# A change to a kernel

A Trainium2 kernel in raw Bass. Each change is traced through the code before it is run; then its result is given, and at the end why.

## The inputs

From the reference program:

~~~python
kernel_name = 'mk_conv_preact_d4_conv_nchw128_4a3cc7'
~~~

The reference program's inputs, by name, type and shape:

~~~text
x: float32 [8, 128, 64, 64]
L0_conv_conv_w: float32 [64, 64, 3, 3]
L0_conv_conv_b: float32 [64]
L0_conv_expand_w: float32 [64, 128]
L0_conv_concat_w: float32 [128, 64]
L0_conv_concat_b: float32 [64]
L0_conv_ln_g: float32 [64]
L0_conv_ln_b: float32 [64]
L0_conv_in_w: float32 [64, 256]
L0_conv_in_b: float32 [256]
L0_conv_conv1d_w: float32 [3, 128]
L0_conv_conv1d_b: float32 [128]
L0_conv_xproj_w: float32 [128, 36]
L0_conv_dt_w: float32 [4, 128]
L0_conv_dt_b: float32 [128]
L0_conv_A_log: float32 [128, 16]
L0_conv_D_ssm: float32 [128]
L0_conv_out_w: float32 [128, 64]
L0_conv_out_b: float32 [64]
L1_conv_w_down: float32 [128, 128, 9]
L1_conv_w_up: float32 [128, 128, 9]
L1_conv_w_right: float32 [128, 128, 9]
L1_conv_w_left: float32 [128, 128, 9]
L2_conv_w1: float32 [128, 128, 5, 1]
L2_conv_w3: float32 [128, 1, 3, 1]
L2_conv_w4: float32 [128, 3, 1, 8]
L3_conv_offset_w: float32 [27, 128, 3, 3]
L3_conv_offset_b: float32 [27]
L3_conv_dcn_w: float32 [128, 128, 3, 3]
L3_conv_dcn_b: float32 [128]
L3_conv_gamma: float32 [128]
L3_conv_beta: float32 [128]
~~~

## The kernel

This version passes the check below. Parts that the changes do not touch are left out, as marked.

~~~python
from contextlib import ExitStack
import concourse.bass as bass
import numpy as np
from concourse import mybir
F32 = mybir.dt.float32
F32R = mybir.dt.float32r
U32 = mybir.dt.uint32
ALU = mybir.AluOpType
ACT = mybir.ActivationFunctionType
AX_X = mybir.AxisListType.X
P = 128
B, H, W = 8, 64, 64
HW = H * W
CH = 512
NCH = HW // CH
ROWS = CH // W
HALF = 64
NS = 16
PADH, PADW = 3, 2
HP, WP = H + 2 * PADH, W + 2 * PADW
# ... lines 21 to 24 left out
def after(eng, sem, k, lag=0):
    eng.wait_ge(sem, k + (1 + CREDIT - lag))
def apart(eng, passed):
    eng.sem_inc(passed, 1)
def host_constants():
# ... lines 30 to 41 left out
    base = np.zeros((P, 2, NCH, TAPS, 4), np.float32)
    for t in range(HW // P):
# ... lines 44 to 47 left out
def group_norm_scales(nc, ctx_outer, G, summed=False):
    with ExitStack() as ctx:
# ... lines 50 to 55 left out
        (s_step, s_ps, s_std), done = G.gn_sems, G.gn_done
        S = done * (B + 8)
        G.gn_done += 1
        with nc.Block() as block:
            @block.vector
            def _(dve):
                if summed:
                    for half in (4, 2, 1):
                        if half < 4:
                            dve.wait_ge(s_step, S + 3 - half)
                        x = G.sums[:].rearrange("p b a c -> p (b a) c")
                        nc.vector.tensor_tensor(x[:, :, 0:half], x[:, :, 0:half], x[:, :, half:2 * half], ALU.add).then_inc(s_step, 1)
                    dve.wait_ge(s_step, S + 3)
                    nc.vector.tensor_scalar(moments[:].rearrange("p a b -> p b a"), G.sums[:, :, :, 0], 1.0 / HW, None,
                                            ALU.mult).then_inc(s_step, B)
                else:
                    for b in range(B):
                        nc.vector.bn_aggr(mv[:, b, :], G.stats[:, b, :, :].rearrange("p c s -> p (c s)")).then_inc(s_step, 1)
                    dve.wait_ge(s_step, S + B)
                    nc.vector.tensor_copy(moments[:, 0, :], mv[:, :, 0]).then_inc(s_step, 1)
                    nc.vector.tensor_tensor(var[:], mv[:, :, 0], mv[:, :, 0], ALU.mult).then_inc(s_step, 1)
                    dve.wait_ge(s_step, S + B + 2)
                    nc.vector.tensor_tensor(moments[:, 1, :], mv[:, :, 1], var[:], ALU.add).then_inc(s_step, 1)
                dve.wait_ge(s_ps, done + 1)
                nc.vector.tensor_copy(mean[:], ps[:]).then_inc(s_step, 1)
                dve.wait_ge(s_step, S + B + 4)
                nc.vector.tensor_tensor(var[:], mean[:, 0, :], mean[:, 0, :], ALU.mult).then_inc(s_step, 1)
                dve.wait_ge(s_step, S + B + 5)
                nc.vector.tensor_tensor(mean[:, 1, :], mean[:, 1, :], var[:], ALU.subtract).then_inc(s_step, 1)
                dve.wait_ge(s_std, done + 1)
                nc.vector.reciprocal(G.rstd[:], mv[:, :, 0]).then_inc(s_step, 1)
                dve.wait_ge(s_step, S + B + 7)
                nc.vector.scalar_tensor_tensor(G.shift[:], mean[:, 0, :], -1.0, G.rstd[:], ALU.mult, ALU.mult).then_inc(s_step, 1)
                dve.wait_ge(s_step, S + B + 8)
            @block.tensor
            def _(pe):
                pe.wait_ge(s_step, S + B + 3)
# ... lines 93 to 95 left out
            def _(act):
                act.wait_ge(s_step, S + B + 6)
                nc.scalar.activation(mv[:, :, 0], mean[:, 1, :], ACT.Sqrt, bias=G.eps5[:, 0:1]).then_inc(s_std, 1)
def layer1(nc, G, outer, x1_dram):
    NG, NI, LINES = 2, G.NI, H - 1
# ... lines 101 to 103 left out
    with ExitStack() as ctx:
        def sb(name, shape, dt=F32):
            return ctx.enter_context(nc.sbuf_tensor(name, shape, dt))
        def sem(name):
            return ctx.enter_context(nc.semaphore(name))
# ... lines 109 to 121 left out
        s_conv = [sem(f"p_conv{s}") for s in range(NG)]
        s_half = [sem(f"p_half_copied{s}") for s in range(NG)]
        s_sum = [sem(f"p_sum{s}") for s in range(NG)]
# ... lines 125 to 128 left out
        XV = G.X[:].rearrange("p b (h w) -> p b h w", h=H)
        first_x1 = G.ring[:, 0:HW // (4 * P), :].rearrange("p r e -> p (r e)").rearrange("p (h w) -> p h w", h=H)
# ... lines 131 to 136 left out
        with nc.Block() as block:
            @block.sync
            def _(sp):
                sp.dma_start(raw[:], G.d[names[0]]).then_inc(s_raw, 16)
                for b in range(NI, B):
                    sp.dma_start(G.X[:, b, 0:HALFWAY * W], x1_dram[:, b * HW:b * HW + HALFWAY * W]).then_inc(G.x_landed[b], 16)
                for b in range(G.KEEP, B):
                    sp.dma_start(G.X[:, b, HALFWAY * W:HW], x1_dram[:, b * HW + HALFWAY * W:(b + 1) * HW]).then_inc(s_late, 16)
                weights2.load(sp)
                sp.dma_start(first_x1[:].rearrange("p h w -> p (h w)"), x1_dram[:, 0:HW]).then_inc(G.first_x1_landed, 16)
# ... lines 147 to 150 left out
            def _(pool):
# ... lines 152 to 154 left out
                clear = G.ring[0:W + 1, HW // (4 * P):, :]
# ... lines 156 to 164 left out
            def _(act):
                def split(d):
                    if d >= 2:
                        for s in range(NG):
                            act.wait_ge(s_conv[s], LINES * (d - 1))
# ... lines 170 to 173 left out
                def copy_half(d, t, s):
                    act.wait_ge(s_conv[s], t + LINES * d)
                    act.activation(sums[s][:], ps[s][:, 1, :, :], ACT.Copy).then_inc(s_half[s], 1)
                def normalise(s, first, n):
                    for b in range(NI * s, NI * s + NI):
                        x = XV[:, b, bass.ds(first, n), :].rearrange("p h w -> p (h w)")
                        act.activation(x, x, ACT.Identity, bias=G.shift[:, b:b + 1],
                                       scale=G.rstd[:, b:b + 1]).then_inc(s_norm[s], 1)
# ... lines 182 to 212 left out
            def _(pe):
                for d in range(4):
                    pe.wait_ge(s_wlo, d + 1)
                    with pe.Fori(1, H) as t:
                        for s in range(NG):
# ... lines 218 to 227 left out
                            mm.then_inc(s_conv[s], 1)
            @block.vector
            def _(dve):
# ... lines 231 to 234 left out
                def add_first_x1(t):
                    dve.wait_ge(s_lo[0], t + (1 + H * 3))
                    x = line(3, 0, t)[:, 0, :]
                    dve.tensor_tensor(x, x, first_x1[:, :, t * -1 + (H - 1)], ALU.add).then_inc(s_added, 1)
                for d in range(4):
# ... lines 240 to 243 left out
                    with dve.Fori(1, H) as t:
                        for s in range(NG):
                            dve.wait_ge(s_half[s], t + LINES * d)
                            dve.tensor_tensor(sums[s][:], ps[s][:, 0, :, :], sums[s][:], ALU.add).then_inc(s_sum[s], 1)
                            if d == 0:
                                dve.wait_ge(s_norm[s], t * NI)
                            dve.wait_ge(s_sum[s], t + LINES * d)
                            inflow = sums[s][:].rearrange("p w i -> p i w")
                            dve.scalar_tensor_tensor(hi[s], inflow, 0.0, line(d, s, t), ALU.max, ALU.add).then_inc(s_hi[s], 1)
                            dve.scalar_tensor_tensor(line(d, s, t), inflow, 0.0, line(d, s, t), ALU.max,
                                                     ALU.add).then_inc(s_new[s], 1)
# ... lines 255 to 262 left out
class Layer2Weights:
    def __init__(self, nc, G, outer, ctx):
        def sb(where, name, shape):
            return where.enter_context(nc.sbuf_tensor(name, shape, F32))
        self.G = G
        G.w7, G.edge, G.w4 = sb(outer, "l2_w7", [P, K7, P]), sb(outer, "l2_edge", [P, 4, P]), sb(outer, "l2_w4", [P, GT, P])
# ... lines 269 to 272 left out
    def load(self, sp):
        d = self.G.d
        sp.dma_start(self.w1[:], d["l2_w1"]).then_inc(self.landed, 16)
        sp.dma_start(self.w3[:].rearrange("p a o -> p (a o)"), d["l2_w3"].to_broadcast([P, K3 * P])).then_inc(self.landed, 16)
        sp.dma_start(self.w4g[:], d["l2_w4"]).then_inc(self.landed, 16)
    def make(self, pool):
# ... lines 279 to 286 left out
        for j in range(K7):
            first = True
            for a in range(K3):
                if 0 <= j - a < K1:
                    dst = w7[:, j, :] if first else tmp[:]
                    done(pool.tensor_tensor(dst, w1[:, j - a, :], w3[:, a, :], ALU.mult))
                    if not first:
                        done(pool.tensor_tensor(w7[:, j, :], w7[:, j, :], tmp[:], ALU.add))
                    first = False
        for e, (a, b1) in enumerate([(0, 3), (0, 4), (2, 0), (2, 1)]):
            done(pool.tensor_tensor(tmp[:], w1[:, b1, :], w3[:, a, :], ALU.mult))
            done(pool.tensor_scalar(edge[:, e, :], tmp[:], -1.0, None, ALU.mult))
# ... lines 299 to 301 left out
def load_images_and_weights(nc, G, T, x_dram, clear):
    with ExitStack() as ctx:
        def sb(name, shape, dt=F32):
            return ctx.enter_context(nc.sbuf_tensor(name, shape, dt))
# ... lines 306 to 321 left out
        with nc.Block() as block:
# ... lines 323 to 334 left out
            def _(sp):
                sp.dma_start(G.small[:], G.d["small"]).then_inc(s_ld, 16)
                for b in range(4):
                    sp.dma_start(G.X[:, b, :], x_dram[b]).then_inc(G.x_landed[b], 16)
# ... lines 339 to 353 left out
                for b in range(4, B):
                    sp.dma_start(G.X[:, b, :], x_dram[b]).then_inc(G.x_landed[b], 16)
# ... lines 356 to 374 left out
            def _(dve):
                def statistics(first, last):
                    for b in range(first, last):
                        dve.wait_ge(G.x_landed[b], 16)
                        for c in range(NCH):
                            nc.vector.bn_stats(G.stats[:, b, c, :], G.X[:, b, c * CH:(c + 1) * CH]).then_inc(s_st, 1)
# ... lines 381 to 391 left out
                dve.tensor_tensor(T.in_b[:], T.in_b[:], ps[:, 4, 0:2], ALU.add).then_inc(s_v, 1)
                dve.tensor_scalar(inw[:], in_raw[:, 0:P], ln_g, None, ALU.mult).then_inc(s_v, 1)
                dve.tensor_scalar(T.inz[:], in_raw[:, P:2 * P], ln_g, None, ALU.mult).then_inc(s_v, 1)
                dve.wait_ge(s_v, 7)
                dve.scalar_tensor_tensor(T.scan_b[:, 0:1], c1w[:, 2:3], T.in_b[:, 0:1], T.conv1d_b[:], ALU.mult, ALU.add).then_inc(s_v, 1)
                dve.wait_ge(s_v, 9)
                dve.scalar_tensor_tensor(T.scan_b[:, 1:2], c1w[:, 1:2], T.in_b[:, 0:1], T.scan_b[:, 0:1], ALU.mult, ALU.add).then_inc(s_v, 1)
                dve.wait_ge(s_v, 10)
                dve.scalar_tensor_tensor(T.scan_b[:, 2:3], c1w[:, 0:1], T.in_b[:, 0:1], T.scan_b[:, 1:2], ALU.mult, ALU.add).then_inc(s_v, 1)
                for k in range(3):
                    dve.tensor_tensor(T.scan_in[:, k, :], inw[:], c1row[:, k * P:(k + 1) * P], ALU.mult).then_inc(s_v, 1)
                dve.tensor_scalar(T.D[:], d_ssm, 1.0, None, ALU.mult).then_inc(s_v, 1)
# ... lines 404 to 407 left out
                dve.tensor_tensor(T.fin_b[0:HALF, :], T.fin_b[0:HALF, :], out_b[0:HALF, :], ALU.add).then_inc(s_v, 1)
                dve.wait_ge(s_exp, 1)
                dve.tensor_scalar(T.A[:], T.A[:], -1.0, None, ALU.mult).then_inc(s_v, 1)
# ... lines 411 to 414 left out
        with nc.Block() as block:
            @block.sync
            def _(sp):
                for half in (0, HALF):
                    sp.dma_start(T.scale_hw[half:half + HALF, :], G.rstd[HALF:P, :]).then_inc(s_hw, 16)
                    sp.dma_start(T.shift_hw[half:half + HALF, :], G.shift[HALF:P, :]).then_inc(s_hw, 16)
                sp.wait_ge(s_hw, 64)
def layer0(nc, G, x_dram, x1_dram, c_dram):
# ... lines 423 to 427 left out
    with ExitStack() as ctx:
        def sb(name, shape, dt=F32):
            return ctx.enter_context(nc.sbuf_tensor(name, shape, dt))
# ... lines 431 to 445 left out
        xb = sb("m_xb", [P, 2, ROWS + 2, W])
        xn = sb("m_xn", [P, 2, ROWS + 2, W + 2])
# ... lines 448 to 462 left out
        load_images_and_weights(nc, G, T, x_dram, (xn[:].rearrange("p a h w -> p (a h w)"), xb[:].rearrange("p a h w -> p (a h w)"),
                                                   xnc[:].rearrange("p a f -> p (a f)")))
        XF = G.X[:].rearrange("p b f -> p (b f)")
        def slots(first, n):
            return XF[:, first * HW:first * HW + n * CH].rearrange("p (n t) -> p n t", t=CH)
# ... lines 468 to 476 left out
        def sem(name):
            q = ctx.enter_context(nc.semaphore("m_" + name))
            credited.append(q)
            return q
# ... lines 481 to 484 left out
        s.dterm, s.y, s.out, s.fin, s.add = (sem(n) for n in ("dterm", "y", "out", "fin", "add"))
        s.B, s.dA, s.U, s.S, s.HC, s.sum = (sem(n) for n in ("B", "dA", "U", "S", "HC", "sum"))
        s.norm, s.xn, s.c_out = sem("norm"), sem("xn"), sem("c_out")
# ... lines 488 to 496 left out
        PE_AT = {0: ["tap 0"], 1: ["tap 1"], 2: ["tap 2", "gate input"], 5: ["project B, C", "project dt"], 8: ["centre"],
# ... lines 498 to 507 left out
        def front_pe(g, b, c, what):
# ... lines 509 to 527 left out
            if what == "gate input":
# ... lines 529 to 538 left out
        def front_act(g, b, c, what):
            act, par = nc.scalar, c % 2
            if what == "norm":
# ... lines 542 to 544 left out
                def tokens(part, first, last):
                    return act.activation(xnc[part, c % 4, first:last], xa[part, par, first:last], ACT.Identity,
                                          bias=G.shift[part, bass.ds(b, 1)], scale=G.rstd[part, bass.ds(b, 1)])
# ... lines 548 to 558 left out
            if what == "pad":
# ... lines 560 to 562 left out
                def rows(part, first, last):
                    return act.activation(xn[part, par, first:last, 1:1 + W], xb[part, par, first:last, :], ACT.Identity,
                                          bias=T.shift_hw[part, bass.ds(b, 1)], scale=T.scale_hw[part, bass.ds(b, 1)])
                if c == 0:
                    act.activation(xn[HALF:P, par, 0, :], T.zero[HALF:P, :], ACT.Copy)
                    rows(slice(0, HALF), 0, ROWS)
                    rows(slice(HALF, P), 1, ROWS + 2).then_inc(s.xn, 1)
                elif c == NCH - 1:
                    act.activation(xn[HALF:P, par, ROWS + 1, :], T.zero[HALF:P, :], ACT.Copy)
                    rows(slice(0, P), 0, ROWS + 1).then_inc(s.xn, 1)
                else:
                    rows(slice(0, P), 0, ROWS + 2).then_inc(s.xn, 1)
            if what == "centre":
                after(act, s.p1, g)
                after(act, s.u, g, 1)
                act.activation(tc[:], pf[0][:], ACT.Identity, bias=T.centred_b[:, 0:1])
                act.activation(sq[:], pf[0][:], ACT.Square, bias=T.centred_b[:, 0:1]).then_inc(s.sq, 1)
            if what == "deviation":
                after(act, s.var, g)
                act.activation(sq[:], pf[1][:], ACT.Ln, bias=G.eps5[:, 0:1]).then_inc(s.lnv, 1)
                after(act, s.lnv, g)
                act.activation(pf[1][:], sq[:], ACT.Exp, scale=-0.5).then_inc(s.rstd, 1)
            if what == "silu":
# ... lines 586 to 588 left out
                if c == 0:
                    act.activation(xc[:, par, 0:1], pf[0][:, 0:1], ACT.Silu, bias=T.scan_b[:, 0:1])
                    act.activation(xc[:, par, 1:2], pf[0][:, 1:2], ACT.Silu, bias=T.scan_b[:, 1:2])
                first = 2 if c == 0 else 0
                act.activation(xc[:, par, first:CH], pf[0][:, first:CH], ACT.Silu, bias=T.scan_b[:, 2:3]).then_inc(s.xc, 1)
                after(act, s.z, g)
                after(act, s.out, g, 4)
                act.activation(sz[:, c % 4, :], pf[1][:], ACT.Silu, bias=T.in_b[:, 1:2]).then_inc(s.sz, 1)
                act.preload_act_table_set("natural_log_exp_and_others")
            if what == "dt argument":
                after(act, s.dtp, g)
                after(act, s.r3, g, 1)
                act.activation(ea[:], pf[1][:], ACT.Abs, bias=T.dt_b[:, 0:1]).then_inc(s.abs, 1)
                after(act, s.dtx, g, 2)
                act.activation(dt[:, par, :], pf[1][:], ACT.Relu, bias=T.dt_b[:, 0:1]).then_inc(s.xb, 1)
                after(act, s.abs, g)
                act.activation(ea[:], ea[:], ACT.Exp, scale=-1.0).then_inc(s.e, 1)
# ... lines 606 to 612 left out
            if what == "log":
                after(act, s.e, g)
                after(act, s.dt, g, 1)
                act.activation(rest[:], ea[:], ACT.Identity, bias=T.one[:, 0:1]).then_inc(s.one, 1)
                after(act, s.one, g)
                act.activation(ln[:], rest[:], ACT.Ln).then_inc(s.ln, 1)
                act.activation(rest[:], rest[:], ACT.Identity, bias=T.minus[:, 0:1]).then_inc(s.r1, 1)
        def front_pool(g, b, c, what):
# ... lines 621 to 627 left out
            if what == "softplus":
# ... lines 629 to 632 left out
                pool.tensor_tensor(rest[:], rest[:], ln[:], ALU.add).then_inc(s.r3, 1)
            if what == "dt":
                after(pool, s.r3, g)
                after(pool, s.xb, g)
                pool.tensor_tensor(dt[:, par, :], dt[:, par, :], rest[:], ALU.add).then_inc(s.dt, 1)
            if what == "dt * x":
# ... lines 639 to 641 left out
                pool.tensor_tensor(dtx[:, par, :], dt[:, par, :], xc[:, par, :], ALU.mult).then_inc(s.dtx, 1)
        def front_dve(g, b, c, what):
            dve, par = nc.vector, c % 2
            if what == "normalise":
# ... lines 646 to 649 left out
                dve.tensor_tensor(un[:, par, 2:2 + CH], tc[:], pf[1][:], ALU.mult).then_inc(s.u, 1)
        def program(eng, at, chunk, front, finish, before=lambda: None):
# ... lines 652 to 673 left out
        with nc.Block() as block:
            @block.sync
            def _(sp):
# ... lines 677 to 684 left out
                def x_hw(g, b, c):
                    after(sp, s.xn, g, 2)
                    top, bottom = int(c == 0), int(c == NCH - 1)
                    first, last = c * ROWS - 1 + top, (c + 1) * ROWS + 1 - bottom
                    apart(sp, s.passed)
                    sp.dma_start(xb[HALF:P, c % 2, top:ROWS + 2 - bottom, :].rearrange("p h w -> p (h w)"),
                                 x_dram[bass.ds(b, 1), HALF:P, first * W:last * W]
                                 .rearrange("o p f -> p (o f)")).then_inc(s.xbl[c % 2], 16)
                    sp.dma_start(xb[0:HALF, c % 2, 0:ROWS, :].rearrange("p h w -> p (h w)"),
# ... lines 694 to 698 left out
                def store(g, c):
                    after(sp, s.add, g)
# ... lines 701 to 712 left out
                def reload(b):
                    apart(sp, s.passed)
                    sp.dma_start(G.X[:, bass.ds(b, 1), :].rearrange("p o f -> p (o f)"),
                                 x1_dram[:, bass.ds(b * HW, HW)]).then_inc(G.x_landed[b], 16)
# ... lines 717 to 752 left out
                after(sp, s.sum, NS * G_LAST + NS - 1)
                after(sp, s.dA, NS * B * NCH + LEAD - 1)
                for b in range(KEEP, G.NI):
                    sp.dma_start(G.X[:, b, 0:HW // 2], x1_dram[:, b * HW:b * HW + HW // 2]).then_inc(G.x_landed[b], 16)
# ... lines 757 to 762 left out
            def _(pe):
                def sum_state(g, n):
# ... lines 765 to 767 left out
                    pe.matmul(pY[:], G.ident, hc[:, n % NHC, :], start=False, stop=(n == NS - 1),
                              skip_group_check=True).then_inc(s.sum, 1)
# ... lines 770 to 778 left out
                def taps(g, c):
# ... lines 780 to 782 left out
                    after(pe, s.xn, g)
                    for k in range(2):
                        yield pe.matmul(out, T.low[HALF:P, k, :], xn[HALF:P, c % 2, 2:2 + ROWS, 2 * k:2 * k + W],
                                        start=False, stop=False)
                    for k in range(3):
                        yield pe.matmul(out, T.pairs[:, k, :], xn[:, c % 2, 0:ROWS, k:k + W], start=False, stop=False)
# ... lines 789 to 811 left out
            def _(act):
                after(act, s.border, 0)
                def direct_term(g, c):
                    after(act, s.y, g, 1)
                    act.activation(pY[:], xc[:, c % 2, :], ACT.Copy, scale=T.D[:, 0:1]).then_inc(s.dterm, 1)
                def result(g, b, c):
                    after(act, s.out, g)
                    after(act, s.squares, 2 * g, 1)
                    act.activation(fin[:], pO[:], ACT.Relu, bias=T.fin_b[:, 0:1]).then_inc(s.fin, 1)
                def decay(g, n, par):
# ... lines 822 to 825 left out
                    act.activation(dA[:, n % NDA, :], dt[:, par, :], ACT.Exp, scale=T.A[:, n:n + 1]).then_inc(s.dA, 1)
                def statistics(g, b, c):
                    after(act, s.add, g)
# ... lines 829 to 853 left out
            def _(pool):
                def weigh(g, n):
# ... lines 856 to 859 left out
                    after(pool, s.sum, m, NHC)
                    pool.tensor_tensor(hc[:, n % NHC, :], h[:, n, :], Cb[:, n, :], ALU.mult).then_inc(s.HC, 1)
                def result(g, b, c):
                    pool.wait_ge(s.res[c % 2], 8 * g + (16 - 8 * (c % 2)))
                    after(pool, s.fin, g)
                    pool.tensor_tensor(res[:, c % 2, :], res[:, c % 2, :], fin[:], ALU.add).then_inc(s.add, 1)
# ... lines 866 to 873 left out
            def _(dve):
                def gated(g, c):
                    after(dve, s.sum, NS * g + NS - 1)
                    after(dve, s.sz, g)
                    dve.tensor_tensor(sz[:, c % 4, :], pY[:], sz[:, c % 4, :], ALU.mult).then_inc(s.y, 1)
                def chunk(g, b, c, prev, parts_ahead):
                    def product(n):
# ... lines 881 to 884 left out
                        dve.tensor_tensor(pB[:, n % NB, :], dtx[:, c % 2, :], pB[:, n % NB, :], ALU.mult).then_inc(s.U, 1)
                    product(0)
                    for n in range(NS):
# ... lines 888 to 894 left out
                        dve.tensor_tensor_scan(h[:, n, :], dA[:, n % NDA, :], pB[:, n % NB, :],
                                               T.zero[:, 0:1] if c == 0 else h[:, n, CH - 1:CH],
                                               ALU.mult, ALU.add).then_inc(s.S, 1)
# ... lines 898 to 903 left out
def layers2_and_3(nc, G, x1_dram, x3_dram, out):
    E = W + 1
    NT = CH // P
    NG = TAPS * NT
    DEEP = 3
    BEHIND = 2
    RING, ring = DEEP * NT, G.ring
# ... lines 911 to 915 left out
    NCLEAR = -(-E * 2 * P // ((RING - HW // (4 * P)) * 4 * P))
    SPAN = 2 * P
    ROUNDS = E * E // SPAN + 1
    TILES = 4
    IMAGE_STORES = [len(range(i, ROUNDS, TILES)) for i in range(TILES)]
    IMAGE_STORES[(ROUNDS - 1) % TILES] += 1
    assert E * E == (ROUNDS - 1) * SPAN + P + 1 and ROUNDS % 2 == 1
# ... lines 923 to 933 left out
    T_TABLE = {T_AT + 2 * m: m for m in range(ROUNDS)}
# ... lines 935 to 937 left out
    for i in range(NCH):
        at = T_AT + NT * i
        for j in range(TAPS):
            T_PE.setdefault(at + (0, 2, 3)[j // QUADS], []).append((i, j))
        T_ROWS[at - 1] = i
        T_OFFS[at + 4] = i
        T_TURN[at + 5] = i
        T_MASK[at + 6] = i
        for n, steps in enumerate(STEPS):
            T_INDEX[at + 6 + n] = (i, steps)
    ALL = NCH * TAPS
    NORM_STEPS = ((0, (0, 5)), (2, (5, 9)), (3, (9, GN)))
    ADD_AT = {T_AT + NT * i: i for i in range(NCH)}
    X1_LOAD = {max(0, NT * i - 4) // 2: i for i in range(1, NCH)}
    FIRST_NORM_AT = max(T_MASK)
    assert max(ADD_AT) < FIRST_NORM_AT and max(FIRST_NORM_AT + 3, max(T_TABLE) + 3, max(T_INDEX)) < ALL
    with ExitStack() as ctx:
        def sb(name, shape, dt=F32):
            return ctx.enter_context(nc.sbuf_tensor(name, shape, dt))
        def sem(name):
            return ctx.enter_context(nc.semaphore(name))
        table = G.table
        base = sb("d_base", [P, 2, NCH, NG])
        off_w = sb("d_off_w", [P, TAPS + 1, QUAD])
        off_b = sb("d_off_b", [P, 1])
# ... lines 963 to 976 stand in the diff
            mom, gm = sb2("d_moments", [P, 2]), sb2("d_group_moments", [P, 2])
# ... lines 978 to 984 stand in the diff
            V, F, T1 = (sb2(f"d_{n}", [P, 2, NG]) for n in ("V", "F", "T1"))
            I = sb2("d_I", [P, 2, NG], mybir.dt.int32)
            WT = sb2("d_WT", [P, 2, 2, NG])
            J = sb2("d_J", [P, NG])
            tb = sb2("d_table_base", [P, 1])
            IDX = sb2("d_idx", [P, NCH, NG], U32)
            W4 = sb2("d_w4", [P, NCH, NG * 4])
            idx_now = sb2("d_idx_now", [P, 2, NG], U32)
            w_now = sb2("d_w_now", [P, 2, NG * 4])
            R = sb2("d_mix", [P, 3, NT, P])
            samp = sb2("d_samp", [P, 3, CH])
            ps_a = bank("l_ps_a", [P, CH])
            ps_b = bank("l_ps_b", [P, NT, P])
            ps_c = bank("l_ps_c", [P, CH])
            ps_moments = (ps_c[:, 0:2], ps_a[:, 0:2])
            ps_om = ps_c[:, 0:NT * NO].rearrange("p (t o) -> p t o", o=NO)
            acc = bank("d_acc", [P, NT, P])
            ps_s = [bank(f"d_ps_s{i}", [P, NT, P]) for i in range(3)]
            ps_out = bank("d_ps_out", [P, CH])
            s_offs = sem("d_offsets_out")
            s_omT = sem("d_offsets_turned")
            s_tabT = sem("d_table_turned")
            s_tT = sem("d_table_tile_out")
# ... lines 1008 to 1018 left out
            s_xn, s_conv, s_mask = sem("d_xn_ready"), sem("d_offsets_summed"), sem("d_mask")
            credited = (s_offs, s_omT, s_tabT, s_tT, s_math, s_mix, s_turn, s_samp, s_dcn, s_out, s_xn2, s_t4, s_gate,
                        s_t3, s_prod, s_x, s_st2, s_add, s_st1, s_gn, s_gm, s_sd, s_xn, s_conv, s_mask)
            s_x3 = sem("c_x3_stored")
# ... lines 1023 to 1033 left out
            XV = G.X[:].rearrange("p b (h w) -> p b h w", h=H)
            XF = G.X[:].rearrange("p b f -> p (b f)")
# ... lines 1036 to 1056 left out
            with nc.Block() as block:
                @block.sync
                def _(sp):
# ... lines 1060 to 1073 left out
                    for a in range(2):
                        sp.dma_start(table[a, E * E:E * E + 1, :], xn[0:1, 0, 0:2 * P]).then_inc(s_border, 16)
                    sp.wait_ge(s_const, 16 * 7)
                    def image(s):
                        if not s.preparing:
                            return
                        q = s.q
                        after(sp, s_x, NCH * q + (NCH - 1))
                        apart(sp, s_passed)
                        sp.dma_start(x3_dram[q] if isinstance(q, int) else
                                     x3_dram[bass.ds(q, 1)].rearrange("o p f -> p (o f)"),
                                     G.X[:, q, :]).then_inc(s_x3, 16)
                        if s.adding:
                            load_x1(q + 1, 0)
                        flat = table[q % 2]
                        for m in range(ROUNDS):
                            if s.adding and m in X1_LOAD:
                                load_x1(q + 1, X1_LOAD[m])
                            after(sp, s_tT, ROUNDS * q + m)
                            apart(sp, s_passed)
                            if m < ROUNDS - 1:
                                sp.dma_start(flat[SPAN * m:SPAN * (m + 1), :].rearrange("(p s) e -> p (s e)", s=2),
                                             table_tile(s, m)).then_inc(s_tab[m % TILES], 16)
                            else:
                                sp.dma_start(flat[SPAN * m:E * E - 1, :], table_tile(s, m)[:, 0:2 * P]).then_inc(s_tab[m % TILES], 16)
# ... lines 1099 to 1108 stand in the diff
                    pool.memset(zero[:], 0.0).then_inc(s_zero, 1)
                    pool.memset(xn[:].rearrange("p a f -> p (a f)"), 0.0).then_inc(s_zero, 1)
                    pool.memset(tb[:], 0.0).then_inc(s_zero, 1)
                    flat = table.rearrange("a r e -> (a r) e")
                    def image(s):
                        if not s.sampling:
                            return
                        if s.first:
                            pool.wait_ge(s_border, 32)
                            pool.wait_ge(G.table_cleared, 16 * NCLEAR)
                        for i in range(TILES):
                            pool.wait_ge(s_tab[i], 16 * IMAGE_STORES[i] * s.p + 16 * IMAGE_STORES[i])
                            apart(pool, s_passed)
                        for c in range(NCH):
                            gG = NCH * s.p + c
                            pool.wait_ge(s_inow, gG + 1)
                            apart(pool, s_passed)
                            for k in range(TAPS):
                                after(pool, s_mix, TAPS * gG + k, DEEP)
                                apart(pool, s_passed)
                                for m in range(NT * k, NT * k + NT):
                                    pool.indirect_dma_start(
                                        out=ring[:, m % RING, :], out_offset=None, in_=flat,
                                        in_offset=bass.IndirectOffsetOnAxis(ap=idx_now[:, c % 2, m:m + 1], axis=0),
# ... lines 1133 to 1135 left out
                def _(act):
                    act.wait_ge(s_zero, 4)
                    def rows(dst, ready, p, c, above, below, side, scale, bias):
                        top, bottom = c == 0, c == NCH - 1
                        for r, k in ((0, above if top else 0), (above + ROWS, below if bottom else 0)):
# ... lines 1141 to 1144 left out
                        n = above + ROWS + below - lo - (below if bottom else 0)
                        first = ROWS * c + lo - above
                        apart(act, s_passed_act)
                        act.activation(dst[:, lo:lo + n, side:side + W], XV[:, p, first:first + n, :],
                                       ACT.Identity, bias=bias, scale=scale).then_inc(ready, 1)
# ... lines 1150 to 1154 left out
                    def keep_output(gG):
                        act.wait_ge(s_dcn, TAPS * gG + (TAPS + CREDIT))
                        apart(act, s_passed_act)
                        act.activation(XF[:, bass.ds(CH * gG, CH)], ps_out[:], ACT.Identity,
                                       bias=vecs[:, 0:1]).then_inc(s_out, 1)
                    def sample(s, c, k):
                        gG = NCH * s.p + c
                        if k == 0:
                            act.wait_ge(s_wnow, gG + 1)
                            if c == 0:
                                act.wait_ge(s_x3, 16 * s.p + 16)
                        act.wait_ge(s_land[k % DEEP], 16 * NT * (TAPS // DEEP) * gG + 16 * NT * (k // DEEP + 1))
                        after(act, s_turn, TAPS * gG + k, 3)
                        for t in range(NT):
                            m = NT * k + t
                            r0 = act.activation(R[:, k % 3, t, :], ring[:, m % RING, 0:P], ACT.Copy,
                                                scale=w_now[:, c % 2, 4 * m:4 * m + 1])
# ... lines 1172 to 1178 left out
                    def deviation(q, which):
                        after(act, s_gn, GN * (2 * q + which) + 8)
                        act.activation(t3[:, 1:2], t3[:, 0:1], ACT.Sqrt, bias=G.eps5[:, 0:1]).then_inc(s_sd, 1)
                    def prepare(s, n):
                        if s.preparing:
                            q = s.q
                            if n in L_ROWS:
# ... lines 1186 to 1189 left out
                                rows(xn2[:, i % 2, :, :], s_xn2, q, i, PADH, PADH, PADW, norms[:, 0, 0:1], norms[:, 0, 1:2])
                            if n in L_GATE:
# ... lines 1192 to 1194 left out
                                act.activation(gate[:], ps_b[:].rearrange("p t c -> p (t c)"), ACT.Copy).then_inc(s_gate, 1)
# ... lines 1196 to 1199 left out
                        if s.ahead(T_ROWS, n):
# ... lines 1201 to 1207 left out
                            after(act, s_conv, gT, 2)
                            rows(xn[:, i % 2, 0:(ROWS + 3) * E].rearrange("p (h w) -> p h w", w=E), s_xn, q, i, 2, 1, 1,
                                 norms[:, 1, 0:1], norms[:, 1, 1:2])
                        if s.preparing and n in T_TILE:
                            q, m = s.q, T_TILE[n]
                            after(act, s_tabT, ROUNDS * q + m)
# ... lines 1214 to 1217 left out
                        if s.ahead(T_OFFS, n):
                            q, i = s.ahead(T_OFFS, n)
                            gT = NCH * q + i
                            after(act, s_conv, gT)
                            after(act, s_omT, gT, 1)
                            act.activation(om_s[:], ps_a[:], ACT.Identity, bias=off_b[:, 0:1]).then_inc(s_offs, 1)
                        if s.ahead(T_MASK, n):
# ... lines 1225 to 1228 left out
                            act.activation(mask[:].rearrange("p (k t) -> p k t", t=NT),
# ... lines 1230 to 1243 left out
                def _(pe):
# ... lines 1245 to 1250 left out
                    def gate_tap(q, i, k):
                        gL = NCH * q + i
                        if k == 0:
                            after(pe, s_xn2, gL)
                            after(pe, s_gate, gL, 1)
                            if i == 0:
                                after(pe, s_tT, ROUNDS * q, 1)
                        mm = pe.matmul(ps_b[:].rearrange("p t (h w) -> p (t h) w", w=W), w4[:, k, :],
                                       xn2[:, i % 2, PADH:PADH + ROWS, 2 * k:2 * k + W], start=(k == 0), stop=(k == GT - 1))
                        if k == GT - 1:
                            mm.then_inc(s_t4, 1)
                    def column_tap(q, i, j):
# ... lines 1263 to 1268 left out
                        if j == K7 - 1:
                            for at, first, row in ((0, 0, 0), (NCH - 1, 2, ROWS - 1)):
                                if i == at:
                                    for e in range(2):
                                        y = PADH + (e if at == 0 else ROWS - 2 + e)
                                        pe.matmul(o3[:, row, :], edge[:, first + e, :], xn2[:, i % 2, y, PADW:PADW + W],
                                                  start=False, stop=False, skip_group_check=True)
                        mm = pe.matmul(o3, w7[:, j, :], xn2[:, i % 2, j:j + ROWS, PADW:PADW + W],
# ... lines 1277 to 1279 left out
                    def turn_table(s, q, m):
                        i = min(m // 2, NCH - 1)
                        after(pe, s_tT, ROUNDS * q + m, 1 if s.sampling else 2)
# ... lines 1283 to 1286 left out
                        each = 2 if m < ROUNDS - 1 else 1
                        for later in range(2):
                            for dy in range(2):
                                first = SPAN * m - E * (ROWS * i - 1) + E * dy + later
                                turned = pe.transpose(table_bank(s, m)[:, 2 * later + dy, :],
                                                      xn[:, i % 2, first:first + each * (P - 1) + 1:each], G.ident)
                        turned.then_inc(s_tabT, 1)
                    def offset_tap(q, i, tap):
# ... lines 1295 to 1301 left out
                        at = E * (1 + ki) + kj
                        quad = tap % QUADS
                        mm = pe.matmul(ps_a[QUAD * quad:QUAD * (quad + 1), :], off_w[:, tap, :],
                                       xn[:, i % 2, at:at + ROWS * E].rearrange("p (h w) -> p h w", w=E)[:, :, 0:W],
                                       start=(tap < QUADS), stop=(tap + QUADS >= TAPS))
                        if tap == TAPS - 1:
                            mm.then_inc(s_conv, 1)
                    def sample(s, c, k):
# ... lines 1310 to 1312 left out
                        for t in range(NT):
# ... lines 1314 to 1322 left out
                    def prepare(s, n):
# ... lines 1324 to 1341 left out
                        if s.ahead(T_TURN, n):
# ... lines 1343 to 1346 left out
                            for t in range(NT):
# ... lines 1348 to 1361 left out
                def _(dve):
                    def update(q, i):
# ... lines 1364 to 1366 left out
                        dve.tensor_tensor(gate[:], ps_a[:], gate[:], ALU.mult).then_inc(s_prod, 1)
# ... lines 1368 to 1371 left out
                        x = G.X[:, q, CH * i:CH * (i + 1)]
                        dve.tensor_tensor(x, x, gate[:], ALU.add).then_inc(s_x, 1)
# ... lines 1374 to 1376 left out
                    def add_x1(q, i):
                        gA = NCH * q + i
                        x = XF[:, bass.ds(CH * gA, CH)]
                        if not (isinstance(q, int) and q == 0):
                            dve.wait_ge(s_x1, 16 * gA + (16 - 16 * NCH))
                            apart(dve, s_passed_dve)
                            dve.tensor_tensor(x, x, x1[:], ALU.add).then_inc(s_add, 1)
# ... lines 1384 to 1386 left out
                    def image_norm(q, which, first, last):
# ... lines 1388 to 1397 left out
                        do(0, lambda: dve.tensor_scalar(st3[:], SI[:, q, :], 1.0, None, ALU.mult), True)
                        do(1, lambda: dve.bn_aggr(mv3[:], st3[:]), True)
                        do(2, lambda: dve.tensor_copy(mom[:, 0:1], mv3[:, 0:1]))
                        do(3, lambda: dve.tensor_tensor(t3[:, 0:1], mv3[:, 0:1], mv3[:, 0:1], ALU.mult))
                        do(4, lambda: dve.tensor_tensor(mom[:, 1:2], mv3[:, 1:2], t3[:, 0:1], ALU.add))
# ... lines 1403 to 1405 left out
                        do(6, lambda: dve.tensor_tensor(mv3[:, 0:1], gm[:, 0:1], gm[:, 0:1], ALU.mult))
# ... lines 1407 to 1411 left out
                        do(10, lambda: dve.scalar_tensor_tensor(norm[:, 1:2], gm[:, 0:1], -1.0, norm[:, 0:1], ALU.mult, ALU.mult))
                    def next_table(s):
                        dve.wait_ge(s_math, NM * NCH * s.q + CREDIT)
                        dve.tensor_scalar(tb[:], tb[:], -1.0, float(E * E + 1), ALU.mult, ALU.add).then_inc(s_tb, 1)
                        dve.wait_ge(s_tb, s.q)
                        apart(dve, s_passed_dve)
                    def indices(q, i, first, last):
# ... lines 1419 to 1426 left out
                        do(0, lambda: dve.tensor_tensor(V[:].rearrange("p a (k t) -> p a k t", t=NT),
                                                        ps_om[:, :, 0:2 * TAPS].rearrange("p t (k a) -> p a k t", a=2),
                                                        base[:, :, i, :].rearrange("p a (k t) -> p a k t", t=NT), ALU.add))
# ... lines 1430 to 1436 left out
                        do(8, lambda: dve.tensor_scalar(WT[:, :, 0, :], WT[:, :, 1, :], -1.0, 1.0, ALU.mult, ALU.add))
                        do(9, lambda: dve.scalar_tensor_tensor(J[:], F[:, 0, :], float(E), F[:, 1, :], ALU.mult, ALU.add))
                        do(10, lambda: dve.tensor_scalar(IDX[:, i, :], J[:], tb[:, 0:1], None, ALU.add))
                        do(11, lambda: dve.tensor_tensor(WT[:, 0, :, :], WT[:, 0, :, :],
                                                         mask[:].unsqueeze(1).to_broadcast([P, 2, NG]), ALU.mult))
                        do(12, lambda: dve.tensor_tensor(
# ... lines 1443 to 1445 left out
                            ALU.mult))
# ... lines 1447 to 1455 left out
                    def sample(s, c, k):
# ... lines 1457 to 1461 left out
                        first = NT * (TAPS * c + k)
                        for corner in range(1, 4):
                            for t in range(NT):
                                m = NT * k + t
                                if corner > 1 and t % 2 == 0:
                                    dve.wait_ge(s_acc, first + 2 * (corner - 2) + t // 2 + 1)
                                mixed = dve.scalar_tensor_tensor(
# ... lines 1469 to 1472 left out
                                    ALU.mult, ALU.add)
# ... lines 1474 to 1489 left out
                                if s.adding and n == FIRST_NORM_AT + later:
                                    image_norm(s.q + 1, 0, *steps)
                            if s.adding and n in ADD_AT:
                                add_x1(s.q + 1, ADD_AT[n])
                        if s.ahead(T_INDEX, n):
                            q, (i, steps) = s.ahead(T_INDEX, n)
                            if not s.sampling and (i, steps) == (0, STEPS[0]):
                                dve.wait_ge(s_const, 16 * 7)
                                dve.wait_ge(s_zero, 4)
                            indices(q, i, *steps)
                        if not s.sampling and n == FIRST_CHUNK_AT:
                            next_chunk(0, 0)
                    def image(s):
                        for n in range(ALL):
                            if s.sampling:
                                sample(s, n // TAPS, n % TAPS)
                            prepare(s, n)
                        if s.sampling:
                            dve.wait_ge(s_acc, NG * NCH)
                            dve.sem_inc(s_acc, -NG * NCH)
                    for i in range(NCH):
                        add_x1(0, i)
                    for _, steps in NORM_STEPS:
# ... lines 1513 to 1527 stand in the diff
                dve.bn_aggr(mv[:], G.stats[:].rearrange("p b c s -> p (b c s)")).then_inc(s_step, 1)
                dve.wait_ge(s_std, 1)
                dve.reciprocal(scale[:], std[:]).then_inc(s_step, 1)
                dve.wait_ge(s_step, 2)
                dve.tensor_tensor(scale[:], scale[:], vecs[:, 1:2], ALU.mult).then_inc(s_step, 1)
                dve.wait_ge(s_step, 3)
                dve.tensor_tensor(mv[:, 1:2], mv[:, 0:1], scale[:], ALU.mult).then_inc(s_step, 1)
                dve.wait_ge(s_step, 4)
                dve.tensor_tensor(shift[:], vecs[:, 2:3], mv[:, 1:2], ALU.subtract).then_inc(s_step, 1)
                for n in range(2 * B):
# ... lines 1538 to 1547 stand in the diff
                act.activation(std[:], mv[:, 1:2], ACT.Sqrt, bias=G.eps5[:, 0:1]).then_inc(s_std, 1)
# ... lines 1549 to 1571 stand in the diff
        pass
    G.d = d
    x1 = nc.dram_tensor("x1_scratch", (P, B * HW), F32).ap()
    c_rows = nc.dram_tensor("c_scratch", (2, 1, NS * CH), F32).ap()
    x3 = nc.dram_tensor("x3_scratch", (B, P, HW), F32).ap()
    with ExitStack() as ctx:
        def sb(name, shape, dt=F32):
            return ctx.enter_context(nc.sbuf_tensor(name, shape, dt))
        G.X = sb("X", [P, B, HW])
        G.stats = sb("stats", [P, B, NCH, 6])
        G.sums = sb("sums", [P, B, 2, NCH])
        G.small = sb("small", [P, 4 * P + 32])
        G.ident = G.small[:, 0:P]
        G.group_mean = G.small[:, P:2 * P]
        G.mean64 = G.small[:, 2 * P:3 * P]
        G.centre = G.small[:, 3 * P:4 * P]
        G.pick = G.small[:, 4 * P:4 * P + 32]
        G.eps5 = sb("eps5", [P, 1])
        G.rstd = sb("rstd", [P, B])
        G.shift = sb("shift", [P, B])
        G.gn_sems = [ctx.enter_context(nc.semaphore(n)) for n in ("gn_step", "gn_group_moments", "gn_std")]
        G.gn_done = 0
        G.KEEP, G.NI, G.RING = 2, 4, 12
        G.x_landed = [ctx.enter_context(nc.semaphore(f"x_landed{b}")) for b in range(B)]
        for n, stage in (("L0", lambda: layer0(nc, G, d["x"], x1, c_rows)), ("L1", lambda: layer1(nc, G, ctx, x1)),
                         ("L2", lambda: layers2_and_3(nc, G, x1, x3, out))):
            G.tag = n
            if n == "L1":
# ... lines 1600 to 1603 left out
                group_norm_scales(nc, ctx, G, summed=True)
            stage()
def lay_out(i):
    def c(a):
        return np.ascontiguousarray(a)
    small, base = host_constants()
    o = {"x": c(i["x"].reshape(B, P, HW)), "small": small, "base": base}
# ... lines 1611 to 1645 left out
def kernel(**inputs):
# ... lines 1647 to 1652 left out
    out = nc.dram_tensor("out_dram", (B, P, HW), F32, kind="ExternalOutput").ap()
# ... lines 1654 to 1656 left out
~~~

## The check

Each version is built for the chip and then run in the instruction-level simulator with its race detector on. The run must end, and the outputs must be finite and agree with the reference within bounds. A version can fail by a data race, a semaphore race, a deadlock, NaN or inf, wrong values, a read of memory that it has not written, or a refusal by the build. The simulator fills memory that was never written with NaN and refuses most reads of bytes that still belong to an earlier tile.

## Change 1, to the kernel above

~~~diff
--- before.py
+++ after.py
@@ -963,14 +963,19 @@
         dcn_w = sb("d_dcn_w", [P, TAPS, P])
         vecs = sb("d_vecs", [P, 3])
         w7, edge, w4 = G.w7, G.edge, G.w4
+        HB = HW // 2
+        room = sb("l2_room", [P, 2 * HB])
+        s_early0, s_early1 = sem("d_x3_first_half_landed"), sem("d_x3_second_half_landed")
         s_const, s_zero, s_border = sem("d_constants"), sem("d_zeros"), sem("d_border_zeroed")
         with ExitStack() as ctx2:
             def sb2(name, shape, dt=F32):
                 return ctx2.enter_context(nc.sbuf_tensor(name, shape, dt))
             def bank(name, shape):
                 return ctx2.enter_context(nc.psum_tensor(name, shape, F32))
-            xn2 = sb2("l2_xn", [P, 2, ROWS + 2 * PADH, WP])
-            gate = sb2("l2_gate", [P, CH])
+            ROOM2, ROOM3 = 2 * (ROWS + 2 * PADH) * WP, 2 * ((ROWS + 3) * E + 2)
+            xn2 = room[:, 0:ROOM2].rearrange("p (a h w) -> p a h w", a=2, w=WP)
+            gate = room[:, ROOM2:ROOM2 + CH]
+            xn = room[:, ROOM2 + CH:ROOM2 + CH + ROOM3].rearrange("p (a f) -> p a f", a=2)
             zero = sb2("d_zero", [P, PADH * WP])
             st3 = sb2("d_stats", [P, NCH * 6])
             mv3 = sb2("d_mv", [P, 2])
@@ -978,7 +983,6 @@
             t3 = sb2("d_gn_tmp", [P, 2])
             norms = sb2("d_norms", [P, 2, 2])
             x1 = gate
-            xn = sb2("d_xn", [P, 2, (ROWS + 3) * E + 2])
             om_s = sb2("d_om", [P, CH])
             tT = sb2("d_tT", [P, 2, 4 * P])
             mask = sb2("d_mask", [P, NG])
@@ -1099,10 +1103,14 @@
                                 sp.dma_start(flat[E * E - 1:E * E, :],
                                              table_tile(s, m)[P - 1:P, 2 * P:4 * P]).then_inc(s_tab[m % TILES], 16)
                     passes(sp, image)
+                    after(sp, s_conv, NCH * B - 1)
+                    after(sp, s_tabT, ROUNDS * B - 1)
+                    sp.wait_ge(s_x3, 16 * B)
+                    sp.dma_start(room[:, 0:HB], x3_dram[0][:, 0:HB]).then_inc(s_early0, 16)
+                    sp.dma_start(room[:, HB:2 * HB], x3_dram[0][:, HB:2 * HB]).then_inc(s_early1, 16)
                     for i in range(TILES):
                         sp.wait_ge(s_tab[i], 16 * IMAGE_STORES[i] * B)
                     sp.wait_ge(s_border, 32)
-                    sp.wait_ge(s_x3, 16 * B)
                 @block.gpsimd
                 def _(pool):
                     pool.memset(xn2[:].rearrange("p a h w -> p (a h w)"), 0.0).then_inc(s_zero, 1)
@@ -1513,15 +1521,20 @@
                         image_norm(0, 0, *steps)
                     passes(dve, image, end=lambda: statistics(B * NCH - 1))
                     dve.wait_ge(s_st, B * NCH)
-        HB = HW // 2
         mv = sb("b_mv", [P, 2])
         std = sb("b_std", [P, 1])
         scale, shift = sb("b_scale", [P, 1]), sb("b_shift", [P, 1])
-        x3 = sb("b_x3", [P, 4, HB])
-        z = sb("b_z", [P, 2, HB])
+        NX = 4
+        x3 = sb("b_x3", [P, NX, HB])
+        x3_tile = [room[:, 0:HB], room[:, HB:2 * HB]] + [x3[:, i, :] for i in range(NX)]
+        NT = len(x3_tile)
         s_step, s_std, s_z, s_y = (sem(n) for n in ("b_step", "b_std_done", "b_z", "b_y"))
-        s_x3 = [sem(f"b_x3_landed{i}") for i in range(4)]
-        s_sum, s_stored = sem("b_sum"), sem("b_stored")
+        s_x3 = [s_early0, s_early1] + [sem(f"b_x3_landed{i}") for i in range(NX)]
+        s_sumV, s_sumG, s_stored = sem("b_sum_vector"), sem("b_sum_gpsimd"), sem("b_stored")
+        def on_pool(n):
+            return n % 4 == 2
+        def summed(n):
+            return sum(on_pool(k) == on_pool(n) for k in range(n + 1))
         with nc.Block() as block:
             @block.vector
             def _(dve):
@@ -1538,10 +1551,11 @@
                     b, h = n // 2, n % 2
                     dve.wait_ge(s_z, n + 1)
                     x = G.X[:, b, h * HB:(h + 1) * HB]
-                    dve.scalar_tensor_tensor(x, z[:, n % 2, :], 0.1, z[:, n % 2, :], ALU.mult, ALU.max).then_inc(s_y, 1)
-                    dve.wait_ge(s_y, n + 1)
-                    dve.wait_ge(s_x3[n % 4], 16 * (n // 4 + 1))
-                    dve.tensor_tensor(x, x, x3[:, n % 4, :], ALU.add).then_inc(s_sum, 1)
+                    dve.scalar_tensor_tensor(x, x, 0.1, x, ALU.mult, ALU.max).then_inc(s_y, 1)
+                    if not on_pool(n):
+                        dve.wait_ge(s_y, n + 1)
+                        dve.wait_ge(s_x3[n % NT], 16 * (n // NT + 1))
+                        dve.tensor_tensor(x, x, x3_tile[n % NT], ALU.add).then_inc(s_sumV, 1)
             @block.scalar
             def _(act):
                 act.wait_ge(s_step, 1)
@@ -1549,23 +1563,30 @@
                 act.wait_ge(s_step, 5)
                 for n in range(2 * B):
                     b, h = n // 2, n % 2
-                    if n >= 2:
-                        act.wait_ge(s_y, n - 1)
-                    act.activation(z[:, n % 2, :], G.X[:, b, h * HB:(h + 1) * HB], ACT.Identity,
-                                   bias=shift[:, 0:1], scale=scale[:, 0:1]).then_inc(s_z, 1)
+                    x = G.X[:, b, h * HB:(h + 1) * HB]
+                    act.activation(x, x, ACT.Identity, bias=shift[:, 0:1], scale=scale[:, 0:1]).then_inc(s_z, 1)
             @block.gpsimd
             def _(pool):
                 for n in range(2 * B):
-                    b, h = n // 2, n % 2
-                    if n >= 4:
-                        pool.wait_ge(s_sum, n - 3)
-                    pool.dma_start(x3[:, n % 4, :], x3_dram[b][:, h * HB:(h + 1) * HB]).then_inc(s_x3[n % 4], 16)
+                    if on_pool(n):
+                        b, h = n // 2, n % 2
+                        x = G.X[:, b, h * HB:(h + 1) * HB]
+                        pool.wait_ge(s_y, n + 1)
+                        pool.wait_ge(s_x3[n % NT], 16 * (n // NT + 1))
+                        pool.tensor_tensor(x, x, x3_tile[n % NT], ALU.add).then_inc(s_sumG, 1)
             @block.sync
             def _(sp):
+                def load(n):
+                    b, h = n // 2, n % 2
+                    sp.dma_start(x3_tile[n % NT], x3_dram[b][:, h * HB:(h + 1) * HB]).then_inc(s_x3[n % NT], 16)
+                for n in range(2, NT):
+                    load(n)
                 for n in range(2 * B):
                     b, h = n // 2, n % 2
-                    sp.wait_ge(s_sum, n + 1)
+                    sp.wait_ge(s_sumG if on_pool(n) else s_sumV, summed(n))
                     sp.dma_start(out[b][:, h * HB:(h + 1) * HB], G.X[:, b, h * HB:(h + 1) * HB]).then_inc(s_stored, 16)
+                    if n + NT < 2 * B:
+                        load(n + NT)
                 sp.wait_ge(s_stored, 16 * 2 * B)
 def build_program(nc, d, out):
     class G:
~~~

### Trace

1. Hunks, in order.
- Hunk 1 adds `HB`, `room` ([P, 4096] fp32, outer scope), `s_early0` and `s_early1`. `xn2` and `gate` become views of `room`, and so does `xn`.
- Hunk 2 drops the separate `xn` tile.
- Hunk 3 makes SP, after its passes, wait on `s_conv`, `s_tabT` and `s_x3`, then load both halves of `x3_dram[0]` into `room`.
- Hunk 4 drops `z`, makes six x3 tiles, rebinds `NT` to 6, and splits `s_sum` into `s_sumV` and `s_sumG`.
- Hunk 5 has DVE work in place and skip the add where `n % 4 == 2`.
- Hunk 6 has ACT normalise in place, Pool do the skipped adds, and SP issue the loads.

2. View bounds. `WP` is 68, so `ROOM2` = 2·14·68 = 1904. `gate` covers 1904 to 2416. `E` is 65, so `ROOM3` = 2·(11·65+2) = 1434 and `xn` covers 2416 to 3850. The room has 4096 elements. The views are disjoint and in bounds, and each splits evenly: 1904 = 2·14·68 and 1434 = 2·717. The start of `xn` is byte 9664 and its second half starts 2868 bytes later, both multiples of 4, which is the fp32 alignment that the Trainium skill asks for on its SBUF page.

3. Space. During the main block the old three tiles took 7616 + 2048 + 5736 = 15400 B and `room` takes 16384, a growth of 984 B. Is that phase the peak? In the final block the old version held `x3` (4·2048·4 = 32768 B) and `z` (16384 B) beside the outer tiles. The new one holds `x3` and `room`, again 49152 B. The printed tiles freed with `ctx2` are `zero` 816, `st3` 192, `om_s` 2048, `tT` 4096, `mask` 144, `V/F/T1` 864, `I` 288, `WT` 576, `J` 144, `IDX` 1152, `W4` 4608, `idx_now` 288, `w_now` 1152, `R` 6144 and `samp` 6144, plus a few tiny ones. They total about 28.7 KB, under the 32768 B of `x3`. The main phase thus stays about 4 KB below a final phase whose total is unchanged and already fits. The peak does not grow here.

4. Initialisation. The pool memsets of `xn2`, `zero`, `xn` and `tb` give the four increments that `act.wait_ge(s_zero, 4)` expects, and they now write the views. `gate` is written by ACT or by the x1 load before DVE reads it, as under its old name. The unused tail 3850..4095 is read only after the early load fills it.

5. Early load against readers of `xn`. The readers are the offset taps and `turn_table` on PE. `mm.then_inc(s_conv, 1)` fires once per chunk, 64 in all. `after(sp, s_conv, 63)` waits for 64 + CREDIT. `ROUNDS` = 4225 // 256 + 1 = 17, so `turned.then_inc(s_tabT, 1)` fires 136 times, and `after(sp, s_tabT, 135)` asks for exactly 136 + CREDIT. Both thresholds are reachable and both are the last increment. ACT's writes of `xn` are consumed by those taps through `s_xn`. The code uses cumulative indices such as `NCH * q + i`, so no reset per image shows on these two.

6. The border DMAs also read `xn[0:1, 0, 0:2*P]`, and SP's `wait_ge(s_border, 32)` still stands after the early load. Is that read open when `room` is overwritten? Pool, at its first sampling pass, does `pool.wait_ge(s_border, 32)` before any gather. ACT's mixing waits on `s_land`, and PE accumulates from that mixing, in order, before its offset taps for image 7. The last `s_conv` therefore already implies that the border reads ended. The order is transitive and certain.

7. Early load against `xn2` and `gate`. In the pass for q = 7, SP executes `after(sp, s_x, NCH * q + (NCH - 1))`, that is, it waits for the 64th `s_x`. That increment sits on `tensor_tensor(x, x, gate[:], ALU.add)`, the last printed read of `gate`. The product before it reads `ps_a` and the gate; the PE conv results it takes were made from `xn2`. The waits at 1364 to 1371 are left out, but the product needs finished sums. As for `x1 = gate`: its loads occur under `s.adding` for q+1, so none follows for image 8, and DVE consumes image 7's before image 7's updates. That access closes on `s_x`.

8. DRAM source. `x3_dram[0]` was stored with `s_x3`. `sp.wait_ge(s_x3, 16 * B)` = 128 is the full count of eight stores, so every one has landed. This also covers the later `load(n)` from images 1 to 7, since SP passed it in the earlier block. Nothing else waits on SP here, so moving the wait forward cannot make a cycle.

9. Rebinding. `NT` was 4 and is used by closures of the main block (`NT * k + t`). Those bodies belong to a `with nc.Block()` that exits before `NT = len(x3_tile)`. `RING`, `NG` and the tables were computed earlier. After the rebinding only the final block uses `NT`, where 6 is meant. `HB` moves up unchanged.

10. Load counts per slot. Slots 0 and 1 receive 16 from the early loads. SP starts with n = 2..5, then `load(n + 6)` for n = 0..9.
- Slot 0: n = 0, 6, 12, with waits 16, 32, 48. Load 6 follows SP's wait for sum 0; load 12 follows its wait for sum 6.
- Slot 2: n = 2 (Pool, 16), 8 (DVE, 32), 14 (Pool, 48).
- Slot 3: n = 3, 9, 15, all DVE.
Each reload comes only after the sum that waited for the previous load, so two loads never share a semaphore in flight. That is the hazard the Trainium skill warns of on its DMA page, and it is absent.

11. Sum counts. `summed(n)` gives V1, V2, G1, V3 for n = 0..3; n = 6 gives G2; n = 15 gives V12, n = 14 gives G4. DVE increments `s_sumV` 12 times and Pool `s_sumG` 4 times. Each semaphore has one producer, so a wait names one increment. All are reachable: Pool 2 needs `s_y` 3, which DVE reaches without waiting on Pool.

12. In-place chain on `G.X`. ACT writes half n and raises `s_z`. DVE waits `s_z >= n + 1`, rewrites the half and raises `s_y`. The add waits `s_y >= n + 1` on either engine, and the store waits for the sum. The removed `act.wait_ge(s_y, n - 1)` guarded only `z`. No half is touched twice out of order. ACT's write of n+1 is disjoint. The statistics are complete before the block, so overwriting `G.X` does not affect them.

13. Legality. Pool's `tensor_tensor` has SBUF fp32 operands of [128, 2048], no PSUM. The DVE op has `x` as both inputs and output, all starting in one quadrant, with identical patterns. The loads move from Pool to SP, plain copies with no cast. The value is still max(0.1·z, z) + x3.

14. Weighing. No fault was found in the printed lines. The riskiest new access is the early DMA over `room`, closed for `xn` by `after(sp, s_conv, NCH * B - 1)` and `after(sp, s_tabT, ROUNDS * B - 1)`, and for `gate` and `xn2` by the last `s_x` wait. The remaining doubt lies in left-out lines of `passes` and `update`. The version is expected to pass.

Verdict before the run: it passes the check (chance of passing: 86 in 100).

### Result

The version passed the check. It also gave the right result on a Trainium2 chip.

## Why change 1 passed

A near version was refused by the build:

~~~text
AssertionError: ran out of SBUF while allocating tensor b_x3 (dt.float32[128, 6, 2048]); need 49152B, have 33244B (base=196100, top=229344)
  line 1611, in build_program: stage()
  line 1603, in <lambda>: ("L2", lambda: layers2_and_3(nc, G, x1, x3, out))):
  line 1527, in layers2_and_3: x3 = sb("b_x3", [P, NX, HB])
  line 956, in sb: return ctx.enter_context(nc.sbuf_tensor(name, shape, dt))
~~~

From that version to this one (the hunks that bear on the fault; one other is left out):

~~~diff
--- before.py
+++ after.py
@@ -966,5 +966,5 @@
         HB = HW // 2
         room = sb("l2_room", [P, 2 * HB])
-        s_early = sem("d_first_x3_landed")
+        s_early0, s_early1 = sem("d_x3_first_half_landed"), sem("d_x3_second_half_landed")
         s_const, s_zero, s_border = sem("d_constants"), sem("d_zeros"), sem("d_border_zeroed")
         with ExitStack() as ctx2:
@@ -1107,5 +1107,6 @@
                     after(sp, s_tabT, ROUNDS * B - 1)
                     sp.wait_ge(s_x3, 16 * B)
-                    sp.dma_start(room[:], x3_dram[0]).then_inc(s_early, 16)
+                    sp.dma_start(room[:, 0:HB], x3_dram[0][:, 0:HB]).then_inc(s_early0, 16)
+                    sp.dma_start(room[:, HB:2 * HB], x3_dram[0][:, HB:2 * HB]).then_inc(s_early1, 16)
                     for i in range(TILES):
                         sp.wait_ge(s_tab[i], 16 * IMAGE_STORES[i] * B)
@@ -1524,9 +1525,15 @@
         std = sb("b_std", [P, 1])
         scale, shift = sb("b_scale", [P, 1]), sb("b_shift", [P, 1])
-        NX = 6
+        NX = 4
         x3 = sb("b_x3", [P, NX, HB])
-        s_step, s_std, s_y = (sem(n) for n in ("b_step", "b_std_done", "b_y"))
-        s_x3 = [sem(f"b_x3_landed{i}") for i in range(NX)]
-        s_sum, s_stored = sem("b_sum"), sem("b_stored")
+        x3_tile = [room[:, 0:HB], room[:, HB:2 * HB]] + [x3[:, i, :] for i in range(NX)]
+        NT = len(x3_tile)
+        s_step, s_std, s_z, s_y = (sem(n) for n in ("b_step", "b_std_done", "b_z", "b_y"))
+        s_x3 = [s_early0, s_early1] + [sem(f"b_x3_landed{i}") for i in range(NX)]
+        s_sumV, s_sumG, s_stored = sem("b_sum_vector"), sem("b_sum_gpsimd"), sem("b_stored")
+        def on_pool(n):
+            return n % 4 == 2
+        def summed(n):
+            return sum(on_pool(k) == on_pool(n) for k in range(n + 1))
         with nc.Block() as block:
             @block.vector
@@ -1543,12 +1550,11 @@
                 for n in range(2 * B):
                     b, h = n // 2, n % 2
-                    dve.wait_ge(s_y, n + 1)
+                    dve.wait_ge(s_z, n + 1)
                     x = G.X[:, b, h * HB:(h + 1) * HB]
-                    if n < 2:
-                        dve.wait_ge(s_early, 16)
-                        dve.tensor_tensor(x, x, room[:, h * HB:(h + 1) * HB], ALU.add).then_inc(s_sum, 1)
-                    else:
-                        dve.wait_ge(s_x3[(n - 2) % NX], 16 * ((n - 2) // NX + 1))
-                        dve.tensor_tensor(x, x, x3[:, (n - 2) % NX, :], ALU.add).then_inc(s_sum, 1)
+                    dve.scalar_tensor_tensor(x, x, 0.1, x, ALU.mult, ALU.max).then_inc(s_y, 1)
+                    if not on_pool(n):
+                        dve.wait_ge(s_y, n + 1)
+                        dve.wait_ge(s_x3[n % NT], 16 * (n // NT + 1))
+                        dve.tensor_tensor(x, x, x3_tile[n % NT], ALU.add).then_inc(s_sumV, 1)
             @block.scalar
             def _(act):
~~~

The easiest thing to break was SBUF space. `room` is [P, 2 * HB], 2·2048·4 = 16384 B per partition. It is allocated with the outer `sb`, so unlike the `ctx2` tiles it is still held in the final block.

The near version already had `room` and no `z`, but it asked for `NX = 6`: 6·2048·4 = 49152 B. The message gives 33244 B free at `b_x3` (229344 − 196100), a shortfall of 15908 B. It used `room` only for `n < 2`.

This version sets `NX = 4`, so `b_x3` takes 32768 B and 476 B remain from the same base. It still has six slots, because `x3_tile = [room[:, 0:HB], room[:, HB:2 * HB]] + [...]` makes the room's halves slots 0 and 1. The previous kernel held 32768 B of `b_x3` and 16384 B of `b_z`, also 49152 B. The code and the message give this rule: tiles alive together must fit under the top.

Reusing live bytes is guarded by `after(sp, s_conv, NCH * B - 1)`, `after(sp, s_tabT, ROUNDS * B - 1)` and the earlier last wait on `s_x`; `sp.wait_ge(s_x3, 16 * B)` guards the DRAM source. A later refill follows the sum wait of the same slot. A version without these waits was not run.

The trace in hindsight. Step 3 decided the point that the near version fails on: 49152 B before and after in the final block. The message supports it, since 32768 B fits in the 33244 B free. Its main-phase sum recounts to 28656 B, 4112 B under `b_x3`. Steps 5 to 7 settled the reuse of `room`, steps 10 and 11 the refills. Steps 6 and 7 lean on left-out waits, in the mixing path and in `update`, and step 5 takes the order of ACT's `xn` writes before the taps from unprinted lines. The simulator pass settles for its own check that these did not race; the correct chip result is one observed run, not a proof of every schedule.

To carry over. When scratch tiles move from an inner scope into a buffer that outlives it, add up the bytes alive together in each phase, and check that the overwrite waits for the last reader of every view and that the longer-lived buffer replaces other space there.
